# A change to a kernel

A Trainium2 kernel in raw Bass. Each change is traced through the code before it is run; then its result is given, and at the end why.

## The inputs

The reference program's inputs, by name, type and shape:

~~~text
x: float32 [8, 512, 1024]
ctx_512: float32 [8, 512, 256]
L0_ffn_select_weight: float32 [8, 1024, 8]
L0_ffn_select_mean_diff: float32 [8, 1024]
L0_ffn_imp_center: float32 [8]
L0_ffn_imp_slope: float32 [8]
L0_ffn_lora_update: float32 [8, 1024, 8]
L0_ffn_lora_degen: float32 [8, 1024, 8]
L0_ffn_bias_w: float32 [8, 1024]
L0_ffn_debias_w: float32 [8, 1024]
~~~

## The kernel

This version passes the check below. Parts that the changes do not touch are left out, as marked.

~~~python
import concourse.bass as bass
from concourse import mybir
from contextlib import ExitStack
def xattn_ffn(nc: bass.Bass, x, ctx_in, sel_w, sel_mu, imp_center, imp_slope, lora_up, lora_dn,
              bias_w, debias_w, out):
    f32, f16 = mybir.dt.float32, mybir.dt.float16
    ALU = mybir.AluOpType
    ACT = mybir.ActivationFunctionType
    AX = mybir.AxisListType
    P = 128
    B, S, E = x.shape
    CE = ctx_in.shape[2]
    D = 32
    KV = CE // D
    G = E // D // KV
    ST = S // P
    CB = CE // P
    NX, _, NS = sel_w.shape
    EC = E // P
    UNITS = B * KV
    TILES = B * ST
    EPS = 1e-5
    UP = 16.0
    EXP_SCALE = 1.0 / (UP * UP * D ** 0.5)
    SHIFT_UNIT = 4096.0
    NP3 = 3 * D
    STACK = NP3 + 1
    NE = NX * NS
    WC = 2 * NE + NX
    ONE_ROW = 96
    assert NE + NX <= ONE_ROW and G * D == P and S == 512 and NE + NX <= P
    q_scr = nc.dram_tensor("q_split", [B, 2, KV, P, S], f16, kind="Internal").ap()
    k_scr = nc.dram_tensor("k_split", [B, 2, CB, P, S], f16, kind="Internal").ap()
    o_scr = nc.dram_tensor("x_attended", [B, S, G, KV, D], f32, kind="Internal").ap()
    def wait(eng, sem, count):
        if not isinstance(count, int) or count > 0:
            eng.wait_ge(sem, count)
    with ExitStack() as keep:
        sem = lambda name: keep.enter_context(nc.semaphore(name))
        ident = keep.enter_context(nc.sbuf_tensor("ident", [P, P], f32))
        ones = keep.enter_context(nc.sbuf_tensor("ones", [P, P], f32))
        power = keep.enter_context(nc.sbuf_tensor("power", [P, 1], f32))
        consts_set, ident_set = sem("consts_set"), sem("ident_set")
        SLOTS = 4
        q_stack = keep.enter_context(nc.sbuf_tensor("q_stack", [STACK, SLOTS, G, S], f16))
        k_stack = keep.enter_context(nc.sbuf_tensor("k_stack", [STACK, SLOTS, S], f16))
        high_mem = keep.enter_context(nc.sbuf_tensor("high_mem", [P, SLOTS * S], f32))
        highs = high_mem[:].bitcast(f16).rearrange("p (k l s) -> p k l s", k=2, l=SLOTS)
        q_high, k_high = highs[:, 0], highs[:, 1]
        s_in = [sem(f"s_in{i}") for i in range(SLOTS)]
        m_in = [sem(f"m_in{i}") for i in range(SLOTS)]
        rows_set = sem("rows_set")
        def load_unit(sp, u):
            b, h, slot = u // KV, u % KV, u % SLOTS
            c, rows = h * D // P, slice(h * D % P, h * D % P + D)
            high = k_scr[b, 0, c, rows]
            sp.dma_start(q_high[:, slot], q_scr[b, 0, h]).then_inc(m_in[slot], 16)
            sp.dma_start(k_high[:, slot], high.unsqueeze(0).to_broadcast([G, D, S])).then_inc(m_in[slot], 16)
            by_group = lambda part: q_scr[b, part, h].rearrange("(g d) s -> d g s", d=D)
            for row, part in enumerate((0, 0, 1)):
                sp.dma_start(q_stack[row * D:(row + 1) * D, slot], by_group(part)).then_inc(s_in[slot], 16)
            for row, part in enumerate((0, 1, 0)):
                sp.dma_start(k_stack[row * D:(row + 1) * D, slot], k_scr[b, part, c, rows]).then_inc(s_in[slot], 16)
        GROUPS, EARLY = 4, 2
        xa_early = [keep.enter_context(nc.sbuf_tensor(f"xa{i}", [P, ST, E], f32)) for i in range(EARLY)]
        t_in = [sem(f"t_in{i}") for i in range(GROUPS * ST)]
        a_tiles = o_scr.rearrange("b (t p) g h d -> (b t) p (g h d)", p=P)
        kb = lambda name, shape: keep.enter_context(nc.sbuf_tensor(name, shape, f32))
        sel_sb = kb("sel_sb", [P, NX, EC, NS])
        upd_sb = kb("upd_sb", [P, NX, EC, NS])
        deg_sb = kb("deg_sb", [P, NX, EC, NS])
        deg_cols = kb("deg_cols", [P, EC, NE])
        mu_sb = kb("mu_sb", [P, NX, EC])
        deb_sb = kb("deb_sb", [P, NX, EC])
        w_all = kb("w_all", [P, EC, WC])
        down = kb("down", [P, E])
        mix = kb("mix", [P, ST, P])
        prod_mem = kb("prod_mem", [P, 2 * KV * P])
        prod = xa_early[0][:].rearrange("p t e -> p (t e)")[:, 0:3 * NX * NS * EC].rearrange(
            "p (k n s c) -> p k n s c", k=3, n=NX, s=NS)
        c_part = kb("c_part", [P, WC + 2 * NX])
        cst = kb("cst", [P, WC + 2 * NX])
        neg_slope = kb("neg_slope", [P, NX])
        rank = kb("rank", [P, NX])
        w_in, b_in, zeroed, prep, folded = sem("w_in"), sem("b_in"), sem("zeroed"), sem("prep"), sem("folded")
        down_turned, down_copied, cst_done = sem("down_turned"), sem("down_copied"), sem("cst_done")
        with ExitStack() as own:
            sb = lambda name, shape, dt: own.enter_context(nc.sbuf_tensor(name, shape, dt))
            BANKS, SUMS = 3, 3
            row_max = sb("row_max", [P, 2, G * ST], f32)
            shift = sb("shift", [G * ST, 2, P], f16)
            v_in = sb("v_in", [P, 2, ST, D], f32)
            probs = sb("probs", [P, 2, ST, G, S], f32)
            sums = sb("sums", [P, SUMS, G, S], f32)
            den_t = sb("den_t", [P, S], f32)
            inv = sb("inv", [P, 2, S // D], f32)
            o_t = sb("o_t", [P, 2, S], f32)
            HALF = KV // 2
            o_all = sb("o_all", [P, 2, S // D, HALF, D], f32)
            xin, xn = xa_early[EARLY - 1][:, 0:2], xa_early[EARLY - 1][:, 2:4]
            cin = sb("cin", [P, 2, CE], f32)
            q_parts = prod_mem[:].bitcast(f16).rearrange("p (l h s) -> p l h s", l=2, h=KV)
            k_parts = sb("k_parts", [P, 2, CB, 2 * P], f16)
            stats = sb("stats", [P, 2, 2, 6], f32)
            mv = sb("mv", [P, 2, 2], f32)
            var_eps = sb("var_eps", [P, 2], f32)
            rstd = sb("rstd", [P, 2], f32)
            neg_mean = sb("neg_mean1", [P, 2], f32)
            psum = own.enter_context(nc.psum_tensor("psum", [P, 8, S], f32))
            s_ps, st_ps, o_ps = psum[:, 0:G], psum[:, G:G + BANKS], psum[:, G + BANKS]
            tail_mem = probs[:].rearrange("p s t g c -> p s (t g c)")
            as_tiles = lambda v: v.rearrange("p (t e) -> p t e", e=E)
            xa = xa_early + [as_tiles(tail_mem[:, s, 0:ST * E]) for s in range(2)]
            x_out = as_tiles(tail_mem[:, 1, ST * E:2 * ST * E])
            mixT = tail_mem[:, 0, ST * E:ST * E + ST * P].rearrange("p (t m) -> p t m", t=ST)
            y = as_tiles(prod_mem[:])
            yT = high_mem[:].rearrange("p (t c m) -> p t c m", t=2, m=P)
            stats3 = sb("stats3", [P, 2, 2, 6], f32)
            mv3 = sb("mv3", [P, GROUPS, ST, 2], f32)
            var_eps3 = sb("var_eps3", [P, ST], f32)
            neg_mean3 = sb("neg_mean", [P, ST], f32)
            rstd3 = sb("rstd3", [P, GROUPS, ST], f32)
            neg_mr = sb("neg_mr", [P, GROUPS, ST], f32)
            z_sb = sb("z_sb", [P, ST, WC], f32)
            sq = sel_sb[:].rearrange("p n c s -> p (n c s)")[:, 0:ST * NE].rearrange("p (t m) -> p t m", t=ST)
            rows = upd_sb[:].rearrange("p n c s -> p (n c s)")[:, 0:12 * ST * NX].rearrange(
                "p (j t n) -> p j t n", j=12, t=ST)
            y_sq = sb("y_sq", [P, 2, ST], f32)
            top = sb("top", [P, 2, ST], f32)
            z_e = sb("z_e", [P, ST, NX], f32)
            x_scale = sb("x_scale", [P, GROUPS, ST], f32)
            skip_part = sb("skip_part", [P, ST], f32)
            shift_in = [sem("shift_in0"), sem("shift_in1")]
            v_sem = [sem("v_in0"), sem("v_in1")]
            a_out = [sem("a_out0"), sem("a_out1")]
            xo_in, o_scaled = [sem("xo_in0"), sem("xo_in1")], sem("o_scaled")
            max_scored, reduced, max_turned = sem("max_scored"), sem("reduced"), sem("max_turned")
            shift_made, scored, exped, pv_done = sem("shift_made"), sem("scored"), sem("exped"), sem("pv_done")
            front_done, back_done, den_done = sem("front_done"), sem("back_done"), sem("den_done")
            x_in = [sem("x_in0"), sem("x_in1")]
            stats_done, mv_done, var_ready = sem("stats_done"), sem("mv_done"), sem("var_ready")
            rstd_done, xn_done = sem("rstd_done"), sem("xn_done")
            centred = sem("centred")
            turned, high_done, low_done = sem("turned"), sem("high_done"), sem("low_done")
            split_out = sem("split_out")
            o_taken, den_taken, inv_made, o_made = sem("o_taken"), sem("den_taken"), sem("inv_made"), sem("o_made")
            t_out = [sem(f"t_out{i}") for i in range(ST)]
            ln_chain, gate_chain = sem("ln_chain"), sem("gate_chain")
            var_ready3, rstd_done3, y_done = sem("var_ready3"), sem("rstd_done3"), sem("y_done")
            y_turned, yT_done, z_done = sem("y_turned"), sem("yT_done"), sem("z_done")
            z_read, e_ready, e_done, mix_done = sem("z_read"), sem("e_ready"), sem("e_done"), sem("mix_done")
            mix_turned, mixT_done, r_done, final = sem("mix_turned"), sem("mixT_done"), sem("r_done"), sem("final")
            block = own.enter_context(nc.Block())
            NSC = ST * G
            AHEAD = 2
            LEAD = ST + ST // 2
            live = lambda u: 0 <= u < UNITS
            maxima_at = lambda u, t: ((u * ST + t + LEAD) // ST, (t + LEAD) % ST)
            FIRST, PIECES = ST + 1, 3
            tile_of = lambda u: (u + AHEAD) // 2 + FIRST
            whole = lambda n: FIRST <= n < TILES
            BEGIN = ((0, 5, 10, 13, NSC), (0, 4, 8, 12, NSC))
            MIDST = ((2, 7, 12, 15), (2, 6, 10, 14))
            CENTRE_AT = (13, 14)
            filled = [("part", n, i) for n in range(FIRST) for i in range(PIECES)]
            for u in range(-AHEAD, UNITS + 2):
                for t in range(ST):
                    scores = [("score", u, n) for n in range(BEGIN[u % 2][t], BEGIN[u % 2][t + 1])] if live(u) else []
                    half = MIDST[u % 2][t] - BEGIN[u % 2][t]
                    if u % 2 == 1 and t < PIECES and whole(tile_of(u)):
                        filled.append(("part", tile_of(u), t))
                    filled += scores[:half]
                    if t == 2 and live(u + 1):
                        filled.append(("max", u + 1, 0))
                    if t == ST - 1 and u % 2 == 1 and live(u - 1):
                        filled.append(("den", u - 1, 0))
                    filled += scores[half:]
                    if t == 2 and u % 2 == 0 and live(u - 1):
                        filled.append(("den", u - 1, 0))
            KEPT = {"score": 2, "max": 2, "den": 3, "part": 6}
            bank_of, bank_before, free_at, last_in = {}, {}, [0] * BANKS, [None] * BANKS
            for i, use in enumerate(filled):
                bank = min(range(BANKS), key=lambda b: free_at[b])
                if use[0] == "part" and use[1] >= FIRST and use[2] > 0:
                    bank = bank_of["part", use[1], use[2] - 1]
                bank_of[use] = bank
                if last_in[bank] is not None:
                    bank_before[use] = last_in[bank]
                free_at[bank], last_in[bank] = max(i, free_at[bank]) + KEPT[use[0]] + 1, use
            spare = [i for i in range(BANKS) if i != bank_of["den", UNITS - 1, 0]]
            y_ps = s_ps.rearrange("p (t c) s -> p t (c s)", t=2).rearrange("p t (c m) -> p t c m", m=P)
            z_ps = st_ps[:, spare[0]].rearrange("p (t w) -> p t w", t=2)
            mix_ps = st_ps[:, 1 - spare[0]].rearrange("p (t m) -> p t m", t=ST)
            r_ps = psum[:, G + BANKS - 1:].rearrange("p a s -> p (a s)")
            def steps(eng, body):
                for q in range(B + 1):
                    body(q, q % GROUPS, q < B, q > 0)
            o_tiles = out.rearrange("b (t p) e -> (b t) p e", p=P)
            @block.gpsimd
            def _(pool):
                pool.memset(ident[:], 0.0).then_inc(ident_set, 1)
                pool.memset(ones[:], 1.0).then_inc(consts_set, 1)
                pool.memset(power[:], -0.5).then_inc(consts_set, 1)
                pool.wait_ge(ident_set, 1)
                pool.affine_select(out=ident[:], in_=ident[:], compare_op=ALU.not_equal, fill=1.0,
                                   base=0, pattern=[[-1, P]], channel_multiplier=1
                                   ).then_inc(consts_set, 1)
                def inverse_root(n):
                    k = n % 2
                    wait(pool, var_ready, n + 1)
                    wait(pool, xn_done, n - 1)
                    pool.tensor_tensor(rstd[:, k:k + 1], var_eps[:, k:k + 1], power[:], ALU.pow
                                       ).then_inc(rstd_done, 1)
                pool.wait_ge(consts_set, 3)
                pool.memset(k_stack[NP3:STACK], SHIFT_UNIT).then_inc(rows_set, 1)
                pool.wait_ge(rows_set, 1)
                for n in range(2):
                    inverse_root(n)
                pool.memset(c_part[:], 0.0).then_inc(zeroed, 1)
                pool.memset(down[:], 0.0).then_inc(zeroed, 1)
                pool.memset(mix[:], 0.0).then_inc(zeroed, 1)
                for n in range(NX):
                    pool.memset(rank[:, n:n + 1], float(NX - n)).then_inc(zeroed, 1)
                pool.wait_ge(zeroed, 3 + NX)
                pool.memset(down[ONE_ROW:ONE_ROW + 1, :], 1.0).then_inc(zeroed, 1)
                pool.wait_ge(zeroed, 4 + NX)
                for n in range(2, FIRST + 1):
                    inverse_root(n)
                def normalise(u):
                    half, h = u // HALF % 2, u % HALF
                    wait(pool, inv_made, u + 1)
                    wait(pool, o_taken, u + 1)
                    turned_rows = o_t[:, u % 2].rearrange("p (a d) -> p a d", d=D)
                    pool.tensor_tensor(turned_rows, turned_rows,
                                       inv[:, u % 2].unsqueeze(2).to_broadcast([P, S // D, D]),
                                       ALU.mult).then_inc(o_scaled, 1)
                    wait(pool, xo_in[half], 16 * G * HALF * (u // KV + 1))
                    wait(pool, o_scaled, u + 1)
                    pool.tensor_tensor(o_all[:, half, :, h, :], o_all[:, half, :, h, :], turned_rows,
                                       ALU.add).then_inc(o_made, 1)
                def row_root(q, k, t):
                    n = ST * q + t
                    wait(pool, var_ready3, n + 1)
                    pool.tensor_tensor(rstd3[:, k, t:t + 1], var_eps3[:, t:t + 1], power[:],
                                       ALU.pow).then_inc(rstd_done3, 1)
                    wait(pool, rstd_done3, 2 * n + 1)
                    pool.tensor_tensor(neg_mr[:, k, t:t + 1], rstd3[:, k, t:t + 1],
                                       neg_mean3[:, t:t + 1], ALU.mult).then_inc(rstd_done3, 1)
                for u in range(-AHEAD, UNITS + 2):
                    if u == UNITS + 1:
                        row_root(1, 1, 0)
                    if live(u - 1):
                        wait(pool, exped, NSC * u)
                        wait(pool, den_done, u - 1)
                        pool.tensor_tensor(sums[:, (2 * u - 1) % SUMS], probs[:, (u - 1) % 2, 2],
                                           probs[:, (u - 1) % 2, 3], ALU.add).then_inc(back_done, 1)
                    if live(u - 2):
                        normalise(u - 2)
                    if u % 2 == 1 and whole(tile_of(u) + 1):
                        inverse_root(tile_of(u) + 1)
                    if u == UNITS - 1:
                        for t in range(ST):
                            row_root(0, 0, t)
                    if live(u):
                        wait(pool, exped, NSC * u + NSC // 2)
                        wait(pool, den_done, u - 1)
                        pool.tensor_tensor(sums[:, 2 * u % SUMS], probs[:, u % 2, 0], probs[:, u % 2, 1],
                                           ALU.add).then_inc(front_done, 1)
                for n in range(ST + 1, TILES):
                    row_root(n // ST, n // ST % GROUPS, n % ST)
            @block.sync
            def _(sp):
                def load_x(n):
                    b, t = n // ST, n % ST
                    wait(sp, centred, n - 1)
                    wait(sp, turned, PIECES * (n - 2) + 1)
                    sp.dma_start(xin[:, n % 2, :], x[b, t * P:(t + 1) * P, :]).then_inc(x_in[n % 2], 16)
                    sp.dma_start(cin[:, n % 2, :], ctx_in[b, t * P:(t + 1) * P, :]).then_inc(x_in[n % 2], 16)
                def store_split(n):
                    b, cols = n // ST, slice((n - 1) % ST * P, (n % ST + 1) * P)
                    wait(sp, low_done, PIECES * (n + 1))
                    sp.dma_start(q_scr[b, :, :, :, cols].rearrange("l h p s -> p (l h) s"),
                                 q_parts[:].rearrange("p l h s -> p (l h) s")).then_inc(split_out, 16)
                    sp.dma_start(k_scr[b, :, :, :, cols].rearrange("l h p s -> p (l h) s"),
                                 k_parts[:].rearrange("p l h s -> p (l h) s")).then_inc(split_out, 16)
                def send_shift(u):
                    wait(sp, shift_made, u + 1)
                    sp.dma_start(q_stack[NP3:STACK, u % SLOTS].rearrange("r g s -> r (g s)"),
                                 shift[:, u % 2, :]).then_inc(shift_in[u % 2], 16)
                def load_v(u):
                    wait(sp, pv_done, ST * (u - 1))
                    sp.dma_start(v_in[:, u % 2], ctx_in[u // KV, :, u % KV * D:(u % KV + 1) * D]
                                 .rearrange("(t p) d -> p t d", p=P)).then_inc(v_sem[u % 2], 16)
                def store_half(u):
                    b, half = u // KV, u // HALF % 2
                    wait(sp, o_made, u + 1)
                    for g in range(G):
                        sp.dma_start(o_scr[b, :, g, half * HALF:(half + 1) * HALF, :]
                                     .rearrange("(a c) h d -> c a (h d)", c=D),
                                     o_all[g * D:(g + 1) * D, half].rearrange("c a h d -> c a (h d)")
                                     ).then_inc(a_out[half], 16)
                def load_addend(j, g):
                    b, half = j // 2, j % 2
                    wait(sp, a_out[half], 64 * b)
                    for h in range(HALF):
                        cols = slice(((half * HALF + h) * G + g) * D, ((half * HALF + h) * G + g + 1) * D)
                        sp.dma_start(o_all[g * D:(g + 1) * D, half, :, h, :],
                                     x[b, :, cols].rearrange("(a c) d -> c a d", c=D)).then_inc(xo_in[half], 16)
                for n in range(2):
                    load_x(n)
                for dst, src in ((sel_sb, sel_w), (upd_sb, lora_up), (deg_sb, lora_dn)):
                    sp.dma_start(dst[:].rearrange("p n c s -> p n (c s)"),
                                 src.rearrange("n (p c) s -> p n (c s)", c=EC)).then_inc(w_in, 16)
                sp.dma_start(mu_sb[:], sel_mu.rearrange("n (p c) -> p n c", c=EC)).then_inc(w_in, 16)
                sp.dma_start(deb_sb[:], debias_w.rearrange("n (p c) -> p n c", c=EC)).then_inc(w_in, 16)
                for n in range(ST):
                    load_x(n + 2)
                    if n % 2 == 1:
                        store_split(n)
                load_x(ST + 2)
                sp.wait_ge(split_out, 64)
                for u in range(SLOTS):
                    load_unit(sp, u)
                sp.wait_ge(zeroed, 3)
                sp.dma_start(down[NE:NE + NX, :], bias_w).then_inc(b_in, 16)
                sp.dma_start(c_part[0:1, WC:WC + NX], imp_center.rearrange("(o n) -> o n", o=1)).then_inc(b_in, 16)
                sp.dma_start(c_part[0:1, WC + NX:], imp_slope.rearrange("(o n) -> o n", o=1)).then_inc(b_in, 16)
                for u in range(-AHEAD, UNITS + 2):
                    n = tile_of(u)
# ... lines 330 to 355 left out
                def load(q, k, t):
                    n = ST * q + t
                    wait(sp, final, n - GROUPS * ST + 1)
                    for half in range(2):
                        sp.wait_ge(a_out[half], 64 * (q + 1))
                    sp.dma_start(xa[k][:, t, :], a_tiles[n]).then_inc(t_in[ST * k + t], 16)
                def store(q, t):
                    n = ST * q + t
                    sp.wait_ge(final, n + 1)
                    sp.dma_start(o_tiles[n],
                                 x_out[:, t, :]).then_inc(t_out[t], 16)
                def body(q, k, more, before):
                    for t in range(ST):
                        if before:
                            store(q - 1, t)
                        if EARLY < q + GROUPS - 1 < B:
                            load(q + GROUPS - 1, (k + GROUPS - 1) % GROUPS, t)
                for u in (UNITS - 2, UNITS - 1):
                    sp.wait_ge(pv_done, ST * (u + 1))
                    sp.wait_ge(back_done, u + 1)
                    if u == UNITS - 2:
                        for t in range(ST):
                            load(EARLY, EARLY, t)
                store_half(UNITS - 1)
                steps(sp, body)
                for t in range(ST):
                    sp.wait_ge(t_out[t], 16 * B)
            @block.tensor
            def _(pe):
                def score_rows(u, t):
                    if t == 0:
                        wait(pe, m_in[u % SLOTS], 16 * 2 * (u // SLOTS + 1))
                    wait(pe, reduced, ST * u + t)
                    for g in range(G):
                        rows = slice(g * D, (g + 1) * D)
                        last = pe.matmul(s_ps[:, g, :], q_high[rows, u % SLOTS, t * P:(t + 1) * P],
                                         k_high[rows, u % SLOTS, :], start=True, stop=True)
                    last.then_inc(max_scored, 1)
                def bank_free(*use):
                    what, u, n = bank_before.get(use, ("nothing", 0, 0))
                    if what == "score":
                        pe.wait_ge(exped, NSC * u + n + 1)
                    if what == "max":
                        pe.wait_ge(shift_made, u + 1)
                    if what == "den":
                        pe.wait_ge(den_taken, u + 1)
                    if what == "part":
                        pe.wait_ge(low_done, PIECES * u + n + 1)
                def turn_part(n, i):
                    if i == 0:
                        wait(pe, x_in[n % 2], 32 * (n // 2 + 1))
                    else:
                        wait(pe, xn_done, n + 1)
                    bank_free("part", n, i)
                    bank = st_ps[:, bank_of["part", n, i], :]
                    for c in range(CB if i == 0 else KV // 2):
                        src = cin[:, n % 2] if i == 0 else xn[:, n % 2, (i - 1) * E // 2:i * E // 2]
                        last = pe.transpose(bank[:, c * P:(c + 1) * P], src[:, c * P:(c + 1) * P], ident[:])
                    last.then_inc(turned, 1)
                def score_keys(u, begin, end):
                    if begin == 0:
                        wait(pe, s_in[u % SLOTS], 96 * (u // SLOTS + 1))
                        wait(pe, shift_in[u % 2], 16 * (u // 2 + 1))
                    for n in range(begin, end):
                        t, g = n // G, n % G
                        bank_free("score", u, n)
                        for row in range(0, P, D):
                            last = pe.matmul(st_ps[row:row + D, bank_of["score", u, n], :],
                                             k_stack[:, u % SLOTS, t * P + row:t * P + row + D],
                                             q_stack[:, u % SLOTS, g, :], start=True, stop=True)
                        last.then_inc(scored, 1)
                def gather(u, t):
                    if u == 0 and t == 0:
                        pe.wait_ge(cst_done, 1)
                    if t == 0:
                        wait(pe, v_sem[u % 2], 16 * (u // 2 + 1))
                        wait(pe, o_taken, u)
                    wait(pe, exped, NSC * u + G * (t + 1))
                    for g in range(G):
                        last = pe.matmul(o_ps[g * D:(g + 1) * D, :], v_in[:, u % 2, t, :],
                                         probs[:, u % 2, t, g, :], start=(t == 0), stop=(t == ST - 1))
                    last.then_inc(pv_done, 1)
                def first_denominators(u):
                    wait(pe, front_done, u + 1)
                    bank_free("den", u, 0)
                    wait(pe, den_taken, u)
                    for g in range(G):
                        pe.matmul(st_ps[g * D:(g + 1) * D, bank_of["den", u, 0], :], ones[:, 0:D],
                                  sums[:, 2 * u % SUMS, g, :], start=True, stop=False)
                def last_denominators(u):
                    wait(pe, back_done, u + 1)
                    for g in range(G):
                        last = pe.matmul(st_ps[g * D:(g + 1) * D, bank_of["den", u, 0], :], ones[:, 0:D],
                                         sums[:, (2 * u + 1) % SUMS, g, :], start=False, stop=True)
                    last.then_inc(den_done, 1)
                def turn_max(u):
                    wait(pe, reduced, ST * (u + 1))
                    bank_free("max", u, 0)
                    pe.transpose(st_ps[0:G * ST, bank_of["max", u, 0], 0:P], row_max[:, u % 2, :], ident[:]).then_inc(max_turned, 1)
                def turn_down(half):
                    pe.wait_ge(prep, 1)
                    wait(pe, down_copied, half)
                    for i in range(4):
                        last = pe.transpose(o_ps[0:NE, i * P:(i + 1) * P], deg_cols[:, 4 * half + i, :], ident[:])
                    last.then_inc(down_turned, 1)
                def fold_constants():
                    pe.wait_ge(prep, 5)
                    pe.wait_ge(b_in, 48)
                    pe.wait_ge(down_copied, 2)
                    pe.matmul(o_ps[:, 0:WC + 2 * NX], ones[:], c_part[:], start=True, stop=True
                              ).then_inc(folded, 1)
                pe.wait_ge(consts_set, 3)
                for n in range(FIRST):
                    for i in range(PIECES):
                        turn_part(n, i)
                pe.wait_ge(rows_set, 1)
                for u in range(-AHEAD, UNITS + 2):
                    for t in range(ST):
                        if live(maxima_at(u, t)[0]):
                            score_rows(*maxima_at(u, t))
                        if u == -AHEAD and t >= ST // 2:
                            turn_down(t - ST // 2)
                        if u == 1 - AHEAD and t == 0:
                            fold_constants()
                        if t == ST - 1 and live(u - 1) and live(u) and u % 2 == 0:
                            last_denominators(u - 1)
                        if u % 2 == 1 and t < PIECES and whole(tile_of(u)):
                            turn_part(tile_of(u), t)
                        if live(u):
                            score_keys(u, BEGIN[u % 2][t], MIDST[u % 2][t])
                        if t == 0:
                            if live(u - 1):
                                gather(u - 1, ST - 1)
                        elif live(u):
                            gather(u, t - 1)
                        if t == ST - 1 and live(u - 1) and live(u) and u % 2 == 1:
                            first_denominators(u - 1)
                            last_denominators(u - 1)
                        if t == 2 and live(u + 1):
                            turn_max(u + 1)
                        if live(u):
                            score_keys(u, MIDST[u % 2][t], BEGIN[u % 2][t + 1])
                        if t == 2 and live(u - 1) and live(u) and u % 2 == 0:
                            first_denominators(u - 1)
                def turn(q, t):
                    n = ST * q + t
                    if n == 0:
                        pe.wait_ge(reduced, ST * UNITS)
                    wait(pe, y_done, n + 1)
                    wait(pe, yT_done, n - 1)
                    for c in range(EC):
                        last = pe.transpose(y_ps[:, t % 2, c, :], y[:, t % 2, c:E:EC], ident[:])
                    last.then_inc(y_turned, 1)
                def project(q, t):
                    n = ST * q + t
                    if n == 0:
                        pe.wait_ge(exped, NSC * UNITS)
                    wait(pe, yT_done, n + 1)
                    if t % 2 == 0:
                        wait(pe, z_read, ST // 2 * q + t // 2)
                    for c in range(EC):
                        last = pe.matmul(z_ps[:, t % 2, 0:WC], yT[:, t % 2, c, :], w_all[:, c, :],
                                         start=(c == 0), stop=(c == EC - 1))
                    last.then_inc(z_done, 1)
                def turn_mix(q):
                    if q == 0:
                        pe.wait_ge(den_taken, UNITS)
                        pe.wait_ge(o_taken, UNITS)
                    wait(pe, mix_done, q + 1)
                    wait(pe, mixT_done, q)
                    for t in range(ST):
                        last = pe.transpose(mix_ps[:, t, :], mix[:, t, :], ident[:])
                    last.then_inc(mix_turned, 1)
                def result(q, t):
                    n = ST * q + t
                    wait(pe, mixT_done, q + 1)
                    wait(pe, final, n)
                    for half in range(2):
                        last = pe.matmul(r_ps[:, half * 512:(half + 1) * 512], mixT[:, t, :],
                                         down[:, half * 512:(half + 1) * 512], start=True, stop=True)
                    last.then_inc(r_done, 1)
                def body(q, k, more, before):
                    following = more and not (isinstance(q, int) and q == B - 1)
                    if not before:
                        turn(q, 0)
                        turn(q, 1)
                        project(q, 0)
                        turn(q, 2)
                        project(q, 1)
                        first_denominators(UNITS - 1)
                        last_denominators(UNITS - 1)
                    if before:
                        turn_mix(q - 1)
                        result(q - 1, 0)
                    if more:
                        turn(q, 3)
                        project(q, 2)
                    if before:
                        result(q - 1, 1)
                    if following:
                        turn(q + 1, 0)
                    if more:
                        project(q, 3)
                    if before:
                        result(q - 1, 2)
                    if following:
                        turn(q + 1, 1)
                        project(q + 1, 0)
                    if before:
                        result(q - 1, 3)
                    if following:
                        turn(q + 1, 2)
                        project(q + 1, 1)
                steps(pe, body)
            @block.scalar
            def _(act):
                def copy_down(half):
                    act.wait_ge(down_turned, half + 1)
                    act.activation(down[0:NE, :].rearrange("m (p c) -> m c p", c=EC)[:, 4 * half:4 * half + 4, :],
                                   o_ps[0:NE].rearrange("m (c p) -> m c p", p=P), ACT.Copy
                                   ).then_inc(down_copied, 1)
                def copy_constants():
                    act.wait_ge(folded, 1)
                    act.activation(cst[:], o_ps[:, 0:WC + 2 * NX], ACT.Copy).then_inc(cst_done, 1)
                    act.wait_ge(cst_done, 1)
                    act.activation(neg_slope[:], cst[:, WC + NX:], ACT.Copy, scale=-1.0).then_inc(cst_done, 1)
                def make_shift(u):
                    wait(act, max_turned, u + 1)
                    wait(act, shift_in[u % 2], 16 * (u // 2))
                    act.activation(shift[:, u % 2, :], st_ps[0:G * ST, bank_of["max", u, 0], 0:P], ACT.Copy,
                                   scale=-1.0 / SHIFT_UNIT).then_inc(shift_made, 1)
                def centre(n):
                    wait(act, var_ready, n + 1)
                    wait(act, turned, PIECES * (n - 1))
                    act.activation(xn[:, n % 2], xin[:, n % 2, :], ACT.Identity, scale=1.0,
                                   bias=neg_mean[:, n % 2:n % 2 + 1]).then_inc(centred, 1)
                def scale_centred(n):
                    act.wait_ge(centred, n + 1)
                    wait(act, rstd_done, n + 1)
                    act.activation(xn[:, n % 2], xn[:, n % 2], ACT.Copy, scale=rstd[:, n % 2:n % 2 + 1]
                                   ).then_inc(xn_done, 1)
                def high_part(n, i):
                    cols = slice(n % 2 * P, (n % 2 + 1) * P)
                    wait(act, turned, PIECES * n + i + 1)
                    if n % 2 == 0 and i == 0:
                        wait(act, split_out, 32 * (n // 2))
                    bank = st_ps[:, bank_of["part", n, i], :]
                    if i == 0:
                        act.activation(k_parts[:, 0, :, cols],
                                       bank[:, 0:CE].rearrange("p (c s) -> p c s", s=P), ACT.Copy, scale=UP
                                       ).then_inc(high_done, 1)
                    else:
                        act.activation(q_parts[:, 0, 4 * i - 4:4 * i, cols],
                                       bank.rearrange("p (c s) -> p c s", s=P), ACT.Copy, scale=UP
                                       ).then_inc(high_done, 1)
                for n in range(FIRST):
                    centre(n)
                    scale_centred(n)
                    for i in range(PIECES):
                        high_part(n, i)
                centre(FIRST)
                def normalise(q, k, t):
                    n = ST * q + t
                    if n == 0:
                        act.wait_ge(split_out, 64 * B)
                    wait(act, rstd_done3, 2 * n + 2)
                    wait(act, y_turned, n - 1)
                    act.activation(y[:, t % 2, :].rearrange("p (h g d) -> p h g d", h=KV, g=G),
                                   xa[k][:, t, :].rearrange("p (g h d) -> p h g d", h=KV, g=G),
                                   ACT.Identity, scale=rstd3[:, k, t:t + 1], bias=neg_mr[:, k, t:t + 1]).then_inc(y_done, 1)
                for u in range(-AHEAD, UNITS):
                    tile = tile_of(u)
                    def centring_pass():
                        if u % 2 == 0 and whole(tile):
                            scale_centred(tile)
                        if u % 2 == 1 and whole(tile + 1):
                            centre(tile + 1)
                    for t in range(ST):
                        if u % 2 == 1 and t < PIECES and whole(tile):
                            high_part(tile, t)
                        if u == -AHEAD and t >= ST // 2:
                            copy_down(t - ST // 2)
                        if u == 1 - AHEAD and t == 0:
                            copy_constants()
                        if t == ST - 1 and not live(u):
                            centring_pass()
                        if live(u):
                            s = u % 2
                            for n in range(BEGIN[u % 2][t], BEGIN[u % 2][t + 1]):
                                keys, g = n // G, n % G
                                if g == 0:
                                    wait(act, pv_done, ST * (u - 2) + keys + 1)
                                    wait(act, front_done if keys < ST // 2 else back_done, u - 1)
                                if n == MIDST[u % 2][2] and live(u + 1):
                                    make_shift(u + 1)
                                if n == CENTRE_AT[u % 2]:
                                    centring_pass()
                                wait(act, scored, NSC * u + n + 1)
                                act.activation(probs[:, s, keys, g, :], st_ps[:, bank_of["score", u, n], :], ACT.Exp,
                                               scale=EXP_SCALE).then_inc(exped, 1)
                        elif t == 2 and live(u + 1):
# ... lines 657 to 659 left out
                def copy_yT(q, t):
                    n = ST * q + t
                    if n == 0:
                        act.wait_ge(max_scored, ST * UNITS)
                    wait(act, y_turned, n + 1)
                    wait(act, z_done, n - 1)
                    act.activation(yT[:, t % 2], y_ps[:, t % 2], ACT.Copy).then_inc(yT_done, 1)
# ... lines 667 to 699 left out
            def _(dve):
# ... lines 701 to 720 left out
                def largest(u, t):
                    if t == 0:
                        wait(dve, max_turned, u - 1)
                    wait(dve, max_scored, ST * u + t + 1)
                    dve.reduce_max(row_max[:, u % 2, t:G * ST:ST], s_ps[:], AX.X).then_inc(reduced, 1)
                def take_rows(u):
                    wait(dve, pv_done, ST * (u + 1))
                    wait(dve, o_made, u - 1)
                    dve.transpose(o_t[:, u % 2, :], o_ps[:]).then_inc(o_taken, 1)
                def take_denominators(u):
                    wait(dve, den_done, u + 1)
                    wait(dve, inv_made, u)
                    dve.transpose(den_t[:], st_ps[:, bank_of["den", u, 0], :]).then_inc(den_taken, 1)
                def invert(u):
                    wait(dve, den_taken, u + 1)
                    wait(dve, o_made, u - 1)
                    dve.reciprocal(inv[:, u % 2, :], den_t[:, 0:S:D]).then_inc(inv_made, 1)
                def moments(n):
                    first_moments(n)
                    last_moments(n)
                def first_moments(n):
                    dve.wait_ge(x_in[n % 2], 32 * (n // 2 + 1))
                    dve.bn_stats(stats[:, n % 2, 0, :], xin[:, n % 2, 0:512])
                def last_moments(n):
                    dve.bn_stats(stats[:, n % 2, 1, :], xin[:, n % 2, 512:1024]).then_inc(stats_done, 1)
                def variance(n):
                    dve.wait_ge(stats_done, n + 1)
                    wait(dve, xn_done, n - 1)
                    dve.bn_aggr(mv[:, n % 2], stats[:, n % 2]).then_inc(mv_done, 1)
                def guard(n):
                    k = n % 2
                    dve.wait_ge(mv_done, n + 1)
                    dve.tensor_scalar(neg_mean[:, k:k + 1], mv[:, k, 0:1], -1.0, None, ALU.mult)
                    dve.tensor_scalar_add(var_eps[:, k:k + 1], mv[:, k, 1:2], EPS).then_inc(var_ready, 1)
                def low_part(n, i):
                    cols = slice(n % 2 * P, (n % 2 + 1) * P)
                    dve.wait_ge(high_done, PIECES * n + i + 1)
                    bank = st_ps[:, bank_of["part", n, i], :]
                    if i == 0:
                        dve.scalar_tensor_tensor(out=k_parts[:, 1, :, cols],
                                                 in0=bank[:, 0:CE].rearrange("p (c s) -> p c s", s=P), scalar=UP,
                                                 in1=k_parts[:, 0, :, cols], op0=ALU.mult, op1=ALU.subtract
                                                 ).then_inc(low_done, 1)
                    else:
                        heads = slice(4 * i - 4, 4 * i)
                        dve.scalar_tensor_tensor(out=q_parts[:, 1, heads, cols],
                                                 in0=bank.rearrange("p (c s) -> p c s", s=P), scalar=UP,
                                                 in1=q_parts[:, 0, heads, cols], op0=ALU.mult, op1=ALU.subtract
                                                 ).then_inc(low_done, 1)
                def statistics(n):
                    moments(n)
                    variance(n)
                    guard(n)
# ... lines 774 to 779 left out
                LN = 2
                ARGS, GATE = 7, 15
                def row_moments(q, k, t):
                    n, s = ST * q + t, t % 2
                    wait(dve, t_in[ST * k + t], 16 * (q // GROUPS + 1))
                    dve.bn_stats(stats3[:, s, 0, :], xa[k][:, t, 0:512])
                    dve.bn_stats(stats3[:, s, 1, :], xa[k][:, t, 512:1024]).then_inc(ln_chain, 1)
                    dve.wait_ge(ln_chain, LN * n + 1)
                    dve.bn_aggr(mv3[:, k, t, :], stats3[:, s]).then_inc(ln_chain, 1)
                    dve.wait_ge(ln_chain, LN * n + 2)
                    wait(dve, rstd_done3, 2 * (n - ST) + 2)
                    dve.tensor_scalar(neg_mean3[:, t:t + 1], mv3[:, k, t, 0:1], -1.0, None, ALU.mult)
                    dve.tensor_scalar_add(var_eps3[:, t:t + 1], mv3[:, k, t, 1:2], EPS).then_inc(var_ready3, 1)
# ... lines 793 to 815 left out
                def read_z(q, pair):
                    n = ST * q + 2 * pair
                    wait(dve, mix_done, q)
                    wait(dve, z_done, n + 2)
                    dve.tensor_tensor(z_sb[:, 2 * pair:2 * pair + 2, :], z_ps[:, :, 0:WC],
                                      cst[:, 0:WC].unsqueeze(1).to_broadcast([P, 2, WC]), ALU.subtract
                                      ).then_inc(z_read, 1)
# ... lines 823 to 825 left out
                def linker(q, done):
                    count = [done]
                    def link(ins):
                        count[0] += 1
                        ins.then_inc(gate_chain, 1)
                        dve.wait_ge(gate_chain, GATE * q + count[0])
                    return link, count
# ... lines 833 to 916 left out
_INS = ['x', 'ctx_512', 'L0_ffn_select_weight', 'L0_ffn_select_mean_diff', 'L0_ffn_imp_center',
        'L0_ffn_imp_slope', 'L0_ffn_lora_update', 'L0_ffn_lora_degen', 'L0_ffn_bias_w',
        'L0_ffn_debias_w']
def kernel(**inputs):
# ... lines 921 to 926 left out
    for name in _INS:
        a = _np.ascontiguousarray(inputs[name])
        arrays[f"in_{name}_dram"] = a
        args.append(nc.dram_tensor(f"in_{name}_dram", a.shape, _mybir.dt.from_np(a.dtype), kind="ExternalInput").ap())
    args.append(nc.dram_tensor("out_0_dram", inputs['x'].shape, _mybir.dt.float32, kind="ExternalOutput").ap())
# ... lines 932 to 935 left out
~~~

## The check

Each version is built for the chip and then run in the instruction-level simulator with its race detector on. The run must end, and the outputs must be finite and agree with the reference within bounds. A version can fail by a data race, a semaphore race, a deadlock, NaN or inf, wrong values, a read of memory that it has not written, or a refusal by the build. The simulator fills memory that was never written with NaN and refuses most reads of bytes that still belong to an earlier tile.

## Change 1, to the kernel above

~~~diff
--- before.py
+++ after.py
@@ -177,7 +177,7 @@
                     filled += scores[half:]
                     if t == 2 and u % 2 == 0 and live(u - 1):
                         filled.append(("den", u - 1, 0))
-            KEPT = {"score": 2, "max": 2, "den": 3, "part": 6}
+            KEPT = {"score": 2, "max": 2, "den": (3, 5), "part": 6}
             bank_of, bank_before, free_at, last_in = {}, {}, [0] * BANKS, [None] * BANKS
             for i, use in enumerate(filled):
                 bank = min(range(BANKS), key=lambda b: free_at[b])
@@ -186,7 +186,8 @@
                 bank_of[use] = bank
                 if last_in[bank] is not None:
                     bank_before[use] = last_in[bank]
-                free_at[bank], last_in[bank] = max(i, free_at[bank]) + KEPT[use[0]] + 1, use
+                kept = KEPT["den"][use[1] % 2] if use[0] == "den" else KEPT[use[0]]
+                free_at[bank], last_in[bank] = max(i, free_at[bank]) + kept + 1, use
             spare = [i for i in range(BANKS) if i != bank_of["den", UNITS - 1, 0]]
             y_ps = s_ps.rearrange("p (t c) s -> p t (c s)", t=2).rearrange("p t (c m) -> p t c m", m=P)
             z_ps = st_ps[:, spare[0]].rearrange("p (t w) -> p t w", t=2)
@@ -510,6 +511,7 @@
                     n = ST * q + t
                     if n == 0:
                         pe.wait_ge(exped, NSC * UNITS)
+                        pe.wait_ge(den_taken, UNITS - 1)
                     wait(pe, yT_done, n + 1)
                     if t % 2 == 0:
                         wait(pe, z_read, ST // 2 * q + t // 2)
~~~

### Trace

1. The diff, in order.
   - Hunk 1: `KEPT["den"]` becomes `(3, 5)`.
   - Hunk 2: `kept` picks the entry by the parity of the unit. This feeds `free_at`, hence `bank_of` and `bank_before` for the `st_ps` banks 4 to 6, and `spare`, which places `z_ps` and `mix_ps`.
   - Hunk 3: PE waits `den_taken >= UNITS - 1` before `project(0, 0)`.

2. Shapes. `G * D == P` gives G=4. The 1024-wide `bn_stats` halves give E=1024, so KV=8, CE=256, CB=2, ST=4, NSC=16, FIRST=5 and UNITS=8B. Does any other printed line index `KEPT`? Only the conditional expression does, and it takes the tuple only for "den". The types close.

3. First trips of the allocator. The 15 early pieces rotate banks 0, 1, 2 and leave `free_at` at 35, 36, 37. With tile 5 whole, its three parts stay in bank 0 (56). `("max",0,0)` takes bank 1 (39), and unit 0 alternates banks 2 and 1 until bank 0 returns. All of this precedes any odd denominator, so it is unchanged. At u=1, `("den",0,0)` lands in bank 2 at 82 and becomes 86. Scores 14 and 15 take banks 0 and 1.

4. First change. At u=2, banks 0, 2, 1 stand at 101, 101, 99 when `("den",1,0)` takes bank 1. It was set to 103; now it is set to 105. Scores 13 and 14 raise banks 0 and 2 to 104. Score 15 formerly took bank 1; it now takes bank 0 (107). Part (7,0) takes bank 2 (111), and score 0 of unit 3 takes bank 1. The odd denominator therefore gets four uses before its bank is needed, instead of two.

5. Can a moved use overwrite a live bank? `bank_before[use] = last_in[bank]` is recorded for each use, and `bank_free` waits on that tenant's last reader: `exped`, `shift_made`, `den_taken` or `low_done`. `low_part` itself waits `high_done`, so `low_done` covers both readers of a part. Each counter is raised by one engine in order and names an exact use. The waits follow the new assignment automatically.

6. Does the `filled` order equal PE order? On odd u at t=3, PE does scores 12 and 13, both denominator stages, then 14 and 15; the list agrees. On even u at t=2, PE does the first half, `turn_max`, the second half, then `first_denominators`; the list agrees. `last_denominators` opens t=3 before any score, so no tenant comes between `start=True` and `start=False` in that bank. The accumulation bits described for PSUM in the Trainium skill are undisturbed.

7. A middle trip for the even denominator: could the shifted phase make PE wait too early? At u=3, parts of tile 7 hold bank 2. Scores 12 and 13 take banks 0 and 2, `("den",2,0)` takes bank 1 (126 to 130), and 14 and 15 take 0 and 2. Score 0 of unit 4 then reuses bank 1, after two uses, whereas u=1 gave three. The wait is `den_taken >= 3`. `take_denominators(2)` needs `den_done >= 3`, already issued, and earlier inversions. Its place in the DVE unit loop is left out, so a cycle through that order cannot be excluded, though the printed lines show none.

8. The tail. `("den", UNITS-1, 0)` in bank d gives `z_ps` bank 1 if d=0, else 0: never d. `mix_ps` gets the other of banks 0 and 1, possibly d. `r_ps` is `st_ps[2]` plus `o_ps`. So z, mix and r are distinct.

9. Could `z_ps` sit on the bank of `("den", UNITS-2, 0)`, with DVE still reading it? After that denominator only scores 14 and 15 and the last denominator follow, so this is possible. `exped >= NSC * UNITS` does not cover `take_denominators(UNITS-2)`. The added `pe.wait_ge(den_taken, UNITS - 1)` does. Earlier scores, maxima and parts there are covered by all exponentials being finished and by the allocator's waits.

10. Mix and result: `turn_mix(0)` waits `den_taken >= UNITS` and `o_taken >= UNITS`, so d and `o_ps` are released before `mix_ps` and `r_ps` are written.

11. Can the new wait hang? `last_denominators(UNITS-2)` is issued at u=UNITS-1, t=3, before `project`. Its inputs, `front_done` and `back_done` for UNITS-2, come from unit work that precedes the tail. `first_denominators(UNITS-1)` already demands the same count slightly later, after `project(0, 1)`. Only a DVE order putting `take_denominators(UNITS-2)` behind `read_z(0, 0)` would deadlock. That order is left out; `normalise(UNITS-2)` on Pool needs its inverse before `row_root(1, 1, 0)`, which speaks for an early place.

12. Weighing. The bank moves carry their own waits. The riskiest access is the first `z_ps` write over a denominator bank, closed by the added `den_taken` wait. The residual risk is a deadlock through unseen DVE order. The forecast is a pass.

Verdict before the run: it passes the check (chance of passing: 86 in 100).

### Result

The version passed the check. It also gave the right result on a Trainium2 chip.

## Why change 1 passed

A near version failed with a data race:

~~~text
PsumBankConflict: PSUM bank conflict (core 0): PE WRITE(psum) and the earlier DVE READ(psum) both use PSUM bank 4, partitions 0-31, and nothing orders them: the earlier instruction is DVE instruction #730 and engine PE is only synchronized with DVE instructions through #724.
Prior Instruction I-17952 : DVE StreamTranspose wait:S[inv_made]>=62 out=[dt.float32@den_t_set:[[512, 128], [1, 512]]] in=[dt.float32@psum_set+2048:[[4096, 128], [1, 512]]]  update:S[den_taken]++1
[cut]
~~~

From that version to this one:

~~~diff
--- before.py
+++ after.py
@@ -512,4 +512,5 @@
                     if n == 0:
                         pe.wait_ge(exped, NSC * UNITS)
+                        pe.wait_ge(den_taken, UNITS - 1)
                     wait(pe, yT_done, n + 1)
                     if t % 2 == 0:
~~~

The weak place is the first `z_ps` write. `spare` keeps `z_ps` off the bank of `("den", UNITS - 1, 0)` only; nothing in it excludes the bank of `("den", UNITS - 2, 0)`, which DVE reads in `take_denominators`. `pe.wait_ge(exped, NSC * UNITS)` shows that ScalarE has finished its exponentials and says nothing of that DVE read. The added `pe.wait_ge(den_taken, UNITS - 1)` orders it: `den_taken` is raised by the transpose that reads the bank.

The near version lacks just this line. Its message names a DVE StreamTranspose waiting `S[inv_made]>=62`, which fits `take_denominators(62)`, reading at `psum_set+2048`, that is 4 × 512, bank 4 or `st_ps` bank 0. PE was synchronized with DVE only through #724, and the reader was #730. The PE writer is not named; likely it is `project(0, 0)`, with 62 being `UNITS - 2`.

The deciding rule comes from the message, and the Trainium skill's PSUM page agrees: two engines on one bank and quadrant need an order. The kernel before the change passed without the line; likely its `KEPT` spacing put that denominator in another bank. The moved loop uses stay ordered because `bank_free` follows `bank_before`.

The trace in hindsight. The forecast was right. Step 9 decided it: it named the `UNITS-2` denominator, saw that `exped` does not cover its DVE read, and closed it with the added wait. The near version's message confirms that this overlap is real.

The allocator values recount: 35, 36, 37 after the early pieces, 82 to 86, 99 to 105 instead of 103, and 126 to 130; so do four uses instead of two and two against three.

Steps 7 and 11 rested on the left-out DVE order. The passing run settles their deadlock doubt for this version in the simulator, and the chip run gave the right result too.

To carry over. When a change to an allocator's spacing moves PSUM banks, check views fixed outside the allocator, such as `z_ps`, against the last readers of every bank they may land on, because `bank_before` waits do not cover them.
